# A change to a kernel

A Trainium2 kernel in Tile for eight cores. Each change is traced through the code before it is run; then its result is given, and at the end why.

## The inputs

From the reference program:

~~~python
kernel_name = 'mk_decoder_preln_d1_seqx_r4_139960'
~~~

The reference program's inputs, by name, type and shape, before any split over the cores:

~~~text
x: bfloat16 [8, 112, 512]
ctx_2048: bfloat16 [8, 375, 512]
L0_attn_W_K: bfloat16 [16, 128, 512]
L0_attn_W_Q: bfloat16 [16, 128, 512]
L0_attn_W_V: bfloat16 [16, 128, 512]
L0_attn_W_O: bfloat16 [512, 2048]
L0_xattn_Wq: bfloat16 [512, 512]
L0_xattn_Wk: bfloat16 [512, 512]
L0_xattn_Wv: bfloat16 [512, 512]
L0_ffn_gate_w: bfloat16 [8, 512]
L0_ffn_expert_gate: bfloat16 [8, 352, 512]
L0_ffn_expert_up: bfloat16 [8, 352, 512]
L0_ffn_expert_down: bfloat16 [8, 512, 352]
L0_ffn_shared_gate: bfloat16 [704, 512]
L0_ffn_shared_up: bfloat16 [704, 512]
L0_ffn_shared_down: bfloat16 [512, 704]
~~~

## The kernel

This version passes the check below. Parts that the changes do not touch are left out, as marked.

~~~python
from concourse import bass, mybir
from concourse.kernels.custom_comms.mesh import (
    tile_mesh_allgather_device,
    tile_mesh_alltoall_device,
)
from concourse.masks import make_identity
A = ("core_a", "core_b", "hbm")
BF = mybir.dt.bfloat16
F32 = mybir.dt.float32
U32 = mybir.dt.uint32
I32 = mybir.dt.int32
SEED = float(0x5F3759DF - 0x400000)
ACT = mybir.ActivationFunctionType
OP = mybir.AluOpType
AX = mybir.AxisListType
G8 = [list(range(8))]
PE_ = {mybir.EngineType.PE}
ALL3 = {mybir.EngineType.PE, mybir.EngineType.DVE, mybir.EngineType.Activation}
ALL4 = {mybir.EngineType.PE, mybir.EngineType.DVE, mybir.EngineType.Activation, mybir.EngineType.Pool}
T = 112
D = 512
M = 375
KT = 125
I = 352
CAP = 64
BOUND = 4.0
ISH = 88
NEG = -1.0e10 / 128.0**0.5
# ... lines 29 to 43 left out
def kernel(tc, ins, outs):
    nc = tc.nc
    V, S, P, TE = nc.vector, nc.scalar, nc.gpsimd, nc.tensor
    with tc.sbuf_pool(name="sb", bufs=1) as sb:
        def tl(shape, dt, name, tag=None, bufs=1):
            return sb.tile(shape, dt, name=name, tag=tag or name, bufs=bufs)
        n_ps = [0]
        cur = [None]
        def ptile(shape, dt, name, tag, bufs):
            n_ps[0] += 1
            return cur[0].tile(shape, dt, name=f"{name}_{n_ps[0]}", tag=tag, bufs=bufs)
        def pbk(shape, dt, name):
            return ptile(shape, dt, name, "bk", 8)
        n_st = [0]
        def st():
            n_st[0] += 1
            return f"s{n_st[0]}"
        n_ev = [0]
        def evac(out, in_, eng=None):
            if eng is None:
                eng = "v" if n_ev[0] % 2 == 0 else "s"
                n_ev[0] += 1
            if eng == "v":
                V.tensor_copy(out=out, in_=in_)
            else:
                S.copy(out=out, in_=in_)
        xb = tl([T, D], BF, "xb")
# ... lines 71 to 77 left out
        for i, k in enumerate(("q", "k", "v")):
            nc.sync.dma_start(out=xw_n[:, i, :], in_=ins[f"L0_xattn_W{k}"][:, :])
        ctx_n = tl([KT, 3, D], BF, "ctxn")
        nc.sync.dma_start(out=ctx_n[:], in_=ins["ctx_2048"][0].rearrange("(k p) d -> p k d", p=KT))
        wz = tl([128, D], BF, "wz")
        V.memset(wz[:].bitcast(F32), 0.0)
# ... lines 84 to 91 left out
        P.memset(warm[:], 0.0)
        S.activation(out=warm[:], in_=warm[:], func=ACT.Exp)
        kpad = tl([KT, 3, 32, 32], BF, "kpad")
        V.memset(kpad[:].rearrange("p k h d -> p (k h d)").bitcast(F32), 0.0)
        V.memset(kpad[:, :, :, 16:17], 1.0)
        vaug = tl([KT, 3, 32, 32], BF, "vaug")
        S.mul(out=vaug[:].rearrange("p k h d -> p (k h d)").bitcast(F32), in_=warm[0:KT, :].to_broadcast([KT, 1536]), mul=0.0)
        def rsqrt(y, hx, tmp):
            return [
                lambda: V.tensor_scalar(out=y.bitcast(I32), in0=hx.bitcast(I32), scalar1=-0.5, scalar2=SEED, op0=OP.mult, op1=OP.add),
                lambda: V.tensor_tensor(out=tmp, in0=y, in1=y, op=OP.mult),
                lambda: V.tensor_tensor(out=tmp, in0=tmp, in1=hx, op=OP.mult),
                lambda: V.scalar_tensor_tensor(out=tmp, in0=tmp, scalar=5.0 / 3.0, in1=tmp, op0=OP.subtract, op1=OP.mult),
                lambda: V.scalar_tensor_tensor(out=y, in0=tmp, scalar=1.25, in1=y, op0=OP.add, op1=OP.mult),
            ]
        A2A, AG = {"rearrange": "R P S F -> S P R F"}, {"repeat": "R p f -> S p R f"}
        def exchange(outs, n, stream=None):
            return tc.collective(replica_groups=G8, shared_outs=outs, sems=n, stream=stream or st())
        def send(cc, i, out, in_, kind):
            cc.wait_inc(cc.sems[i], cc.remote_dma_broadcast_einops(out, in_, remote_sem=cc.sems[i], **kind), acquire=[out])
        def layernorm(src, name, st=None):
            if st is None:
                st = tl([T, 6], F32, f"st{name}")
                V.bn_stats(out=st[:], in_=src)
# ... lines 116 to 124 left out
        def transpose_tokens(xn, name):
            pt = pbk([128, 4, T], BF, f"pt{name}")
            for c in range(4):
                TE.transpose(pt[:, c, :], xn[:, c * 128:(c + 1) * 128], ident[0:T, 0:T])
            xt = tl([128, 4, T], BF, f"xt{name}")
            V.tensor_copy(out=xt[:], in_=pt[:])
            return xt
        with tc.psum_pool(name="ps1", bufs=1) as ps1:
            cur[0] = ps1
            with tc.manual_schedule(engines=ALL4):
                pw = pbk([128, 512], F32, "pwz")
                def warm_up(n, first=False, last=False):
                    for i in range(n):
                        TE.matmul(pw[:], lhsT=wz[:, 0:128], rhs=wz[:], start=first and i == 0, stop=last and i == n - 1)
                warm_up(10, first=True)
                xn1, mv1 = layernorm(xb[:], "1")
                stw = tl([64, 6], F32, "stw")
# ... lines 142 to 147 left out
                def w_trans(i, eng):
                    pt = pbk([128, 4, 256], BF, "ptw")
                    for h in range(2):
                        for c in range(4):
                            TE.transpose(pt[:, c, h * 128:(h + 1) * 128], wqkv_n[i][:, h, c * 128:(c + 1) * 128], ident[:])
                    w = tl([128, 4, 256], BF, f"w{i}T")
                    evac(w[:], pt[:], eng)
                    wT.append(w)
# ... lines 156 to 170 left out
                def late(t, first, src, gate):
                    P.tensor_copy(out=first, in_=gate)
                    nc.sync.dma_start(out=t, in_=src)
# ... lines 174 to 190 left out
                iotas = tl([T, CAP], F32, "iotas")
                P.iota(iotas[:], pattern=[[1, CAP]], base=1, channel_multiplier=0, allow_small_or_imprecise_dtypes=True)
                ones = tl([128, 1], BF, "ones")
                P.memset(ones[:], 1.0)
                nbound = tl([KT, 1], F32, "nbound")
                P.memset(nbound[:], -BOUND)
                iota8 = tl([T, 8], F32, "iota8")
                P.iota(iota8[:], pattern=[[1, 8]], base=0, channel_multiplier=0, allow_small_or_imprecise_dtypes=True)
                warm_up(3, last=True)
                qT = tl([128, 2, 8 * T], BF, "qT")
                kT = tl([128, 2, 8 * T], BF, "kT")
                zT = tl([128, 2, 8, T], BF, "zT")
                zr = tl([128, 2, 8, T], BF, "zr")
                def a_qk(h):
                    for w, dst, sc in ((wT[0], qT, 128.0**-0.5), (wT[1], kT, None)):
                        for half in range(2):
# ... lines 207 to 215 left out
                            o = dst[:, h, half * 448:half * 448 + 448]
                            if sc is None:
                                evac(o, pp[:], "sv"[half])
                            elif half == 0:
                                S.mul(out=o, in_=pp[:], mul=sc)
                            else:
                                V.tensor_scalar_mul(out=o, in0=pp[:], scalar1=sc)
                def a_v():
                    for bp in range(4):
                        pp = pbk([T, 512], F32, "pv")
                        for j in range(2):
                            for c in range(4):
                                TE.matmul(pp[:, j * 256:j * 256 + 256], lhsT=xnTv[:, bp * 2 + j, c, :], rhs=wT[2][:, c, :], start=c == 0, stop=c == 3)
                        evac(vtok[:, bp * 2:bp * 2 + 2, :, 0:128], pp[:].rearrange("p (b h f) -> p b h f", b=2, h=2), "sv"[bp % 2])
                def sl(g, j):
                    a = (g % 2) * 4 + j
                    return slice(a * T, a * T + T)
                pes, zns = {}, {}
                rcs = tl([T, 16], F32, "rcs")
                def a_s2(g):
                    h = g // 2
                    pST = pbk([T, 4, T], F32, "pST")
                    for j in range(4):
                        TE.matmul(pST[:, j, :], lhsT=kT[:, h, sl(g, j)], rhs=qT[:, h, sl(g, j)], start=True, stop=False)
                        TE.matmul(pST[:, j, :], lhsT=mask[:], rhs=ident[0:T, 0:T], start=False, stop=True)
                    pe = tl([T, 4, T], BF, f"pe{g}", tag="pe", bufs=4)
                    S.activation(out=pe[:], in_=pST[:], func=ACT.Exp)
                    pes[g] = pe
                def a_s3(g):
                    h = g // 2
                    zn = tl([T, 4, 128], BF, f"zn{g}", tag="zn", bufs=4)
                    zns[g] = zn
                    for u in range(2):
                        pz = pbk([T, 2, 129], F32, "pz")
                        for i in range(2):
                            TE.matmul(pz[:, i, :], lhsT=pes[g][:, 2 * u + i, :], rhs=vtok[:, (g % 2) * 4 + 2 * u + i, h, :], start=True, stop=True)
                        rc = rcs[:, 4 * g + 2 * u:4 * g + 2 * u + 2]
                        V.reciprocal(out=rc, in_=pz[:, :, 128])
                        if u == 0:
                            V.tensor_tensor(out=zn[:, 0:2, :], in0=pz[:, :, 0:128], in1=rc.unsqueeze(2).to_broadcast([T, 2, 128]), op=OP.mult)
                        else:
                            for i in range(2):
                                S.mul(out=zn[:, 2 + i, :], in_=pz[:, i, 0:128], mul=rc[:, i:i + 1])
                def a_s4(g):
                    h = g // 2
                    pt = pbk([128, 4, T], BF, "ptz")
                    for j in range(4):
                        TE.transpose(pt[:, j, :], zns[g][:, j, :], ident[0:T, 0:T])
                    evac(zT[:, h, (g % 2) * 4:(g % 2) * 4 + 4, :], pt[:], "sv"[g % 2])
                a_qk(0)
                cT = tl([128, 4, 3, KT], BF, "cT")
                for k in range(3):
                    pt = pbk([128, 4, 128], BF, "ptc")
                    for c in range(4):
                        TE.transpose(pt[:, c, 0:KT], ctx_n[:, k, c * 128:(c + 1) * 128], ident[0:KT, 0:KT])
                    evac(cT[:, :, k, :], pt[:, :, 0:KT], "svs"[k])
                a_v()
                pt = pbk([128, 2, D], BF, "pto")
# ... lines 274 to 292 left out
                a_s3(1)
                kraw = tl([KT, 3, 32, 16], F32, "kraw", tag="xnT")
                sqk = tl([KT, 3, 32, 16], F32, "sqk")
                ssk = tl([KT, 3, 32], F32, "ssk")
                sskf = ssk[:].rearrange("p k h -> p (k h)")
                rk = tl([KT, 2, 96], F32, "rk")
                kTx = tl([128, 8, M], BF, "kTx")
                def kv_mm(k, w):
                    pp = pbk([KT, 512], F32, "pkv")
                    for c in range(4):
                        TE.matmul(pp[:].rearrange("p (r j) -> p r j", r=8), lhsT=cT[:, c, k, :], rhs=xwTv[:, :, 1 + w, c, :], start=c == 0, stop=c == 3)
                    return pp[:].rearrange("p (h d t) -> p h d t", h=16, t=2)
                def kv_out(k, w, kv, eng):
                    hs = slice(16 * w, 16 * w + 16)
                    evac(kraw[:, k, hs], kv[:, :, :, 0], eng)
                    evac(vaug[:, k, hs, 0:16], kv[:, :, :, 1], eng)
                def kv_proj(k):
                    kv_out(k, 0, kv_mm(k, 0), "s")
                    kv_out(k, 1, kv_mm(k, 1), "v")
                def k_square(k):
                    S.activation(out=sqk[:, k], in_=kraw[:, k], func=ACT.Square)
                def k_sum(k):
                    V.tensor_reduce(out=ssk[:, k, :], in_=sqk[:, k], axis=AX.X, op=OP.add)
                def k_norm(o):
                    y, hx, tmp = rk[:, 0, o], sskf[:, o], rk[:, 1, o]
                    V.tensor_scalar(out=hx, in0=hx, scalar1=16e-6, scalar2=0.5 / 2.25, op0=OP.add, op1=OP.mult)
                    return rsqrt(y, hx, tmp)
                def k_scale(k, h0, h1, eng=P):
                    eng.tensor_tensor(out=kpad[:, k, h0:h1, 0:16], in0=kraw[:, k, h0:h1], in1=rk[:, 0, k * 32 + h0:k * 32 + h1].unsqueeze(2).to_broadcast([KT, h1 - h0, 16]), op=OP.mult)
                def k_trans(k, g0, g1, pt=None):
                    pt = pbk([128, 8, 128], BF, "ptk") if pt is None else pt
                    for g in range(g0, g1):
                        TE.transpose(pt[:, g, 0:KT], kpad[:, k, 4 * g:4 * g + 4, :].rearrange("p h d -> p (h d)"), ident[0:KT, 0:KT])
                    return pt
                def k_move(k, g0, g1, eng, pt):
                    evac(kTx[:, g0:g1, k * KT:(k + 1) * KT], pt[:, g0:g1, 0:KT], eng)
            with exchange([zr[:]], 2, "z") as cc:
                with tc.manual_schedule(engines=ALL4):
# ... lines 331 to 336 left out
                    cl = tl([T, 16], F32, "cl")
                    V.tensor_scalar(out=cl[:], in0=rcs[:], scalar1=1e-30, scalar2=1e20, op0=OP.max, op1=OP.min)
                    ok = tl([T, 16], BF, "ok")
                    V.tensor_tensor(out=ok[:], in0=cl[:], in1=rcs[:], op=OP.is_equal)
# ... lines 341 to 345 left out
                    pk = pbk([1, 16], F32, "pok")
                    TE.matmul(pk[:], lhsT=ones[0:T, :], rhs=ok[:], start=True, stop=True)
                    nk = tl([1, 1], F32, "nk")
                    V.tensor_reduce(out=nk[:], in_=pk[:], axis=AX.X, op=OP.add)
                    sbad = tl([1, 1], I32, "sbad")
                    V.tensor_scalar(out=sbad[:], in0=nk[:], scalar1=16.0 * T, scalar2=None, op0=OP.not_equal)
# ... lines 352 to 370 left out
                    evac(sd_s[:], pt_d[:], "s")
                    pS = pbk([T, T], F32, "fS")
                    pST = pbk([T, T], F32, "fST")
                    pz = pbk([T, 129], F32, "fz")
                    pt = pbk([128, T], BF, "ftz")
                    kv20 = kv_mm(2, 0)
                    po = [pbk([T, 256], F32, "po") for _ in range(2)]
                    for a in range(2):
                        TE.matmul(po[a][:], lhsT=ident[0:T, 0:T], rhs=xb[:, 256 * a:256 * a + 256], start=True, stop=False)
                sbad_v = nc.values_load(sbad[0:1, 0:1], min_val=0, max_val=1)
                with tc.If(sbad_v > 0):
                    with tc.For_i(0, 8) as b:
                        fv = tl([T, 1, 2, 129], BF, "sfv")
                        nc.sync.dma_start(out=fv[:], in_=vtok[:, bass.ds(b, 1), :, :])
                        for h in range(2):
                            fq = tl([128, 1, T], BF, f"sfq{h}")
                            nc.sync.dma_start(out=fq[:], in_=qT[:, h:h + 1, bass.ds(b * T, T)])
                            fk = tl([128, 1, T], BF, f"sfk{h}")
                            nc.sync.dma_start(out=fk[:], in_=kT[:, h:h + 1, bass.ds(b * T, T)])
                            TE.matmul(pS[:], lhsT=fq[:, 0, :], rhs=fk[:, 0, :], start=True, stop=False)
                            TE.matmul(pS[:], lhsT=ident[0:T, 0:T], rhs=mask[:], start=False, stop=True)
                            ng = tl([T, 1], F32, f"sng{h}")
                            V.tensor_reduce(out=ng[:], in_=pS[:], axis=AX.X, op=OP.max, negate=True)
                            lm = tl([T, T], BF, f"slm{h}")
                            V.tensor_scalar(out=lm[:], in0=mask[:], scalar1=ng[:], scalar2=None, op0=OP.add)
                            TE.matmul(pST[:], lhsT=fk[:, 0, :], rhs=fq[:, 0, :], start=True, stop=False)
                            TE.matmul(pST[:], lhsT=lm[:], rhs=ident[0:T, 0:T], start=False, stop=True)
                            fpe = tl([T, T], BF, f"spe{h}")
                            S.activation(out=fpe[:], in_=pST[:], func=ACT.Exp)
                            TE.matmul(pz[:], lhsT=fpe[:], rhs=fv[:, 0, h, :], start=True, stop=True)
                            frc = tl([T, 1], F32, f"src{h}")
                            V.reciprocal(out=frc[:], in_=pz[:, 128:129])
# ... lines 403 to 411 left out
            with tc.manual_schedule(engines=ALL4):
# ... lines 413 to 416 left out
                me = nc.sync.partition_id()
                for i, k in enumerate(("gate", "up")):
                    w = ins[f"L0_ffn_expert_{k}"][bass.ds(me, 1), :, :]
                    late(eg_n[:, i, 0:2, :], eg_n[0:1, i, 0, 0:1], w[:, 0:256, :].rearrange("e (c p) d -> p (e c) d", p=128), zr[0:1, 1, 0, 0:1])
                    late(eg_n[0:96, i, 2, :], eg_n[0:1, i, 2, 0:1], w[:, 256:352, :].rearrange("e p d -> p (e d)"), zr[0:1, 1, 0, 0:1])
                ed_n = tl([128, 4, I], BF, "edn")
                late(ed_n[:], ed_n[0:1, 0, 0:1], ins["L0_ffn_expert_down"][bass.ds(me, 1), :, :].rearrange("e (c p) f -> p (e c) f", p=128), zr[0:1, 1, 0, 0:1])
                nm1 = tl([T, 1], F32, "nm1")
                V.tensor_scalar_mul(out=nm1[:], in0=mv1[:, 0:1], scalar1=-1.0)
                k_square(0)
                kv_out(1, 1, kv11, "v")
                kv_out(2, 0, kv20, "s")
                k_square(1)
                S.activation(out=sqk[:, 2, 0:16], in_=kraw[:, 2, 0:16], func=ACT.Square)
                k_sum(0)
                k_sum(1)
                V.tensor_reduce(out=ssk[:, 2, 0:16], in_=sqk[:, 2, 0:16], axis=AX.X, op=OP.add)
                for f in k_norm(slice(0, 80)):
                    f()
                k_scale(1, 0, 32)
                k_scale(2, 0, 16)
                x1 = tl([T, D], F32, "x1", tag="wQn")
                x1b = tl([T, D], BF, "x1b")
                xt2 = tl([128, 4, T], BF, "xt2")
                st2 = tl([T, 2, 6], F32, "st2")
                def out_proj(a, h):
                    for r in range(8):
                        TE.matmul(po[a][:], lhsT=zr[:, h, r, :], rhs=woTv[:, r, h, 256 * a:256 * a + 256], start=False, stop=h == 1 and r == 7)
                def x1_out(a):
                    ds_ = slice(256 * a, 256 * a + 256)
                    S.activation(out=x1b[:, ds_], in_=po[a][:], func=ACT.Identity, bias=nm1[:])
                    S.copy(out=x1[:, ds_], in_=po[a][:])
                def x1_trans(a):
                    pt = pbk([128, 2, T], BF, "pt2")
                    for c in range(2):
                        TE.transpose(pt[:, c, :], x1b[:, 256 * a + c * 128:256 * a + c * 128 + 128], ident[0:T, 0:T])
                    V.tensor_copy(out=xt2[:, 2 * a:2 * a + 2, :], in_=pt[:])
                    if a == 0:
                        k_scale(0, 0, 32, V)
                    V.bn_stats(out=st2[:, a, :], in_=x1b[:, 256 * a:256 * a + 256])
                def q_mm(u, cs):
                    for c in cs:
                        TE.matmul(pqb[u][:].rearrange("p (r j) -> p r j", r=4), lhsT=xt2[:, c, :], rhs=xwTv[:, 4 * u:4 * u + 4, 0, c, :], start=c == 0, stop=c == 3)
                out_proj(0, 0)
                out_proj(0, 1)
                out_proj(1, 0)
                x1_out(0)
                x1_trans(0)
                out_proj(1, 1)
                x1_out(1)
                pqb = [pbk([T, 256], F32, "pq") for _ in range(2)]
                pqs = [pq[:].rearrange("p (h d) -> p h d", h=16) for pq in pqb]
                pk0 = k_trans(0, 0, 8)
                x1_trans(1)
                q_mm(0, (0, 1))
                q_mm(1, (0, 1))
                q_mm(0, (2, 3))
                q_mm(1, (2, 3))
                k_move(0, 0, 8, "s", pk0)
                mv2 = tl([T, 2], F32, "mv2")
                V.bn_aggr(out=mv2[:], in_=st2[:].rearrange("p a f -> p (a f)"))
                e2 = tl([T, 1], F32, "e2")
                V.tensor_scalar(out=e2[:], in0=mv2[:, 1:2], scalar1=1e-5, scalar2=8e-6 / 36.0, op0=OP.add, op1=OP.mult)
                pk1 = k_trans(1, 0, 8)
                pk2 = k_trans(2, 0, 4)
                kv = kv_mm(2, 1)
                sq = tl([T, 32, 16], F32, "sqq", tag="wKn")
                ssq = tl([T, 32], F32, "ssq")
                rq = tl([T, 32], F32, "rq")
                rqt = tl([T, 32], F32, "rqt")
                qTx = tl([128, 8, T], BF, "qTx")
                def q_sum(u):
                    hs = slice(16 * u, 16 * u + 16)
                    V.tensor_reduce(out=ssq[:, hs], in_=sq[:, hs], axis=AX.X, op=OP.add)
                def q_norm(u):
                    hs = slice(16 * u, 16 * u + 16)
                    V.tensor_scalar(out=ssq[:, hs], in0=ssq[:, hs], scalar1=0.5 / 36.0, scalar2=e2[:], op0=OP.mult, op1=OP.add)
                    for f in rsqrt(rq[:, hs], ssq[:, hs], rqt[:, hs]):
                        f()
                    V.tensor_tensor(out=qpad[:, hs, 0:16], in0=pqs[u], in1=rq[:, hs].unsqueeze(2).to_broadcast([T, 16, 16]), op=OP.mult)
                def q_trans(u, pt):
                    for g in range(4):
                        TE.transpose(pt[:, g, :], qpad[:, 16 * u + 4 * g:16 * u + 4 * g + 4, :].rearrange("p h d -> p (h d)"), ident[0:T, 0:T])
                    return pt
                def q_move(u, pt):
                    evac(qTx[:, 4 * u:4 * u + 4, :], pt[:], "v")
                for u in range(2):
                    S.activation(out=sq[:, 16 * u:16 * u + 16], in_=pqs[u], func=ACT.Square)
                q_sum(0)
                q_norm(0)
                ptq = q_trans(0, pbk([128, 4, T], BF, "ptq"))
                q_sum(1)
                q_move(0, ptq)
                q_norm(1)
                sdT = tl([ISH, 8, D], BF, "sdT")
                tile_mesh_allgather_device(tc, sdT[:], sd_s[:], "R p f -> S p R f", replica_groups=G8, stream="z")
                k_move(1, 0, 8, "s", pk1)
                k_move(2, 0, 4, "s", pk2)
                kv_out(2, 1, kv, "s")
                x1c = tl([T, D], F32, "x1c", tag="won")
                P.tensor_scalar(out=x1c[:], in0=x1[:], scalar1=mv1[:, 0:1], scalar2=None, op0=OP.subtract)
        with tc.psum_pool(name="ps2", bufs=1, reuse_waits="tile") as ps2:
            cur[0] = ps2
            x2 = tl([T, D], F32, "x2", tag="wVn")
            st3 = tl([T, 2, 6], F32, "st3")
            def x_probs(kt_, q, bias, pe, u):
                pST = ptile([KT, 2, 512], F32, "xST", "xs", 2)
                for k in range(3):
                    for i2 in range(2):
                        i = 2 * u + i2
                        TE.matmul(pST[:, i2, k * T:(k + 1) * T], lhsT=kt_[32 * i:32 * i + 32, k * KT:(k + 1) * KT], rhs=q[32 * i:32 * i + 32, :], start=True, stop=True, tile_position=(32 * i, 0))
                S.activation(out=pe[:, 2 * u:2 * u + 2].rearrange("p i k t -> p i (k t)"), in_=pST[:, :, 0:3 * T], func=ACT.Exp, bias=bias)
            def x_values(va, pe):
                po = ptile([128, T], F32, "po", "po", 1)
                for k in range(3):
                    for i in range(4):
                        TE.matmul(po[32 * i:32 * i + 32, :], lhsT=va[:, k, i, :], rhs=pe[:, i, k, :], start=k == 0, stop=k == 2, tile_position=(0, 32 * i))
                ob = tl([128, T], BF, f"xob{n_ps[0]}", tag="xob", bufs=2)
                V.tensor_copy(out=ob[:], in_=po[:])
                return ob
            PIECE = ((0, 6), (6, 8))
            x2b = tl([T, D], BF, "x2b")
            def x_finish(n, pt):
                g0, g1 = PIECE[n]
                nh = 4 * (g1 - g0)
                ds_ = slice(g0 * 64, g1 * 64)
                p = pt[:, g0:g1, :].rearrange("p g (i d) -> p (g i) d", i=4)
                rc = tl([T, 24], F32, f"xrc{n}")
                at = tl([T, 24, 16], F32, f"xat{n}")
                af = at[:, 0:nh, :].rearrange("p h d -> p (h d)")
                eng = P if n == 0 else V
                return [
                    lambda: V.reciprocal(out=rc[:, 0:nh], in_=p[:, :, 16]),
                    lambda: V.tensor_tensor(out=at[:, 0:nh, :], in0=p[:, :, 0:16], in1=rc[:, 0:nh].unsqueeze(2).to_broadcast([T, nh, 16]), op=OP.mult),
                    lambda: V.tensor_tensor(out=x2b[:, ds_], in0=x1c[:, ds_], in1=af, op=OP.add),
                    lambda: eng.tensor_tensor(out=x2[:, ds_], in0=x1[:, ds_], in1=af, op=OP.add),
                    lambda: V.bn_stats(out=st3[:, n, :], in_=x2[:, ds_]),
                ]
            mv3 = tl([T, 2], F32, "mv3")
            rs3 = tl([T, 2], F32, "rs3")
            nmr = tl([T, 2], F32, "nmr")
            def ln3():
                V.bn_aggr(out=mv3[:], in_=st3[:].rearrange("p a f -> p (a f)"))
                V.tensor_scalar_add(out=rs3[:, 0:1], in0=mv3[:, 1:2], scalar1=1e-5)
                P.tensor_tensor(out=rs3[:, 1:2], in0=rs3[:, 0:1], in1=mhalf[:], op=OP.pow)
                P.tensor_scalar(out=nmr[:, 0:1], in0=mv3[:, 0:1], scalar1=rs3[:, 1:2], scalar2=-1.0, op0=OP.mult, op1=OP.mult)
            def route(pt, cs, xtr, eng):
                for c in cs:
                    TE.transpose(pt[:, c - cs[0], :], x2b[:, c * 128:(c + 1) * 128], ident[0:T, 0:T])
                evac(xtr[:, cs[0]:cs[-1] + 1, :], pt[:, 0:len(cs), :], eng)
            def route_mm(pl, xtr, cs):
                for c in cs:
                    for u in range(2):
                        TE.matmul(pl[:], lhsT=xtr[:, c, :], rhs=gwT[:, c, u, :], start=c == 0 and u == 0, stop=c == 3 and u == 1)
            CH = ((0, 128), (128, 128), (256, 96))
            egT = tl([128, 2, 4, I], BF, "egT")
            def eg_trans(i, cp):
                pt = pbk([128, 2, 512], BF, "pte") if cur[0] is not ps2 else ptile([128, 2, 2, 512], BF, "pte", "xs", 2)[:, 0]
                for cc in range(2):
                    c = cp * 2 + cc
                    for m, (o, n) in enumerate(CH):
                        TE.transpose(pt[:, cc, o:o + n], eg_n[0:n, i, m, c * 128:(c + 1) * 128], ident[0:n, 0:n])
                return pt
            def eg_evac(i, cp, pt):
                evac(egT[:, i, cp * 2:cp * 2 + 2, :], pt[:, :, 0:I], "s")
            ptx = ptile([T, 8, 128], BF, "ptx", "ptx", 1)
            xtr = tl([128, 4, T], BF, "xtr")
            with tc.manual_schedule(engines=ALL3):
                pes, obs = [], []
                def x_trans(g):
                    TE.transpose(ptx[:, g, :], obs[g][:], ident[:])
                def x_check():
                    pc = ptile([1, 2], F32, "pc", "fil", 1)
                    TE.matmul(pc[:], lhsT=ones[:], rhs=chk2[:], start=True, stop=True)
                    V.tensor_reduce(out=nok[:], in_=pc[:], axis=AX.X, op=OP.add)
                    V.tensor_scalar(out=xbad[:], in0=nok[:], scalar1=256.0, scalar2=None, op0=OP.not_equal)
                chk = tl([128, 2], F32, "chk")
                chk2 = tl([128, 2], BF, "chk2")
                V.memset(chk[:], 0.0)
                def x_norms(i):
                    y, hx, tmp, o = ((rk[:, 0, :], sskf, rk[:, 1, :], chk[0:KT, 0:1]), (rq[:], ssq[:], rqt[:], chk[0:T, 1:2]))[i]
                    V.scalar_tensor_tensor(out=tmp, in0=y, scalar=4.5, in1=y, op0=OP.mult, op1=OP.mult)
                    V.tensor_tensor(out=tmp, in0=tmp, in1=hx, op=OP.mult)
                    V.tensor_reduce(out=o, in_=tmp, axis=AX.X, op=OP.max)
                nok = tl([1, 1], F32, "nok")
                xbad = tl([1, 1], I32, "xbad")
                V.tensor_tensor(out=sqk[:, 2, 16:32], in0=kraw[:, 2, 16:32], in1=kraw[:, 2, 16:32], op=OP.mult)
                V.tensor_reduce(out=ssk[:, 2, 16:32], in_=sqk[:, 2, 16:32], axis=AX.X, op=OP.add)
                for g in range(8):
                    pes.append(tl([KT, 4, 3, T], BF, f"xpe{g}", tag="xpe", bufs=3))
                    x_probs(kTx[:, g, :], qTx[:, g, :], nbound[:], pes[g], 0)
                    if g >= 2:
                        x_trans(g - 2)
                    if g == 2:
                        q_move(1, q_trans(1, ptile([128, 4, T], BF, "ptq", "fil", 1)))
                    if g == 3:
                        k_move(2, 4, 8, "v", k_trans(2, 4, 8, ptile([128, 8, 128], BF, "ptk", "fil", 1)))
                    if g == 7:
                        fin0 = x_finish(0, ptx)
                        fin0[0]()
                        fin0[1]()
                    x_probs(kTx[:, g, :], qTx[:, g, :], nbound[:], pes[g], 1)
                    if g >= 1:
                        obs.append(x_values(vaug[:, :, 4 * g - 4:4 * g, :], pes[g - 1]))
                    if g == 1:
                        for f in k_norm(slice(80, 96)):
                            f()
                        k_scale(2, 16, 32, V)
                    if g == 4:
                        x_norms(0)
                    if g == 5:
                        x_norms(1)
                        V.tensor_scalar(out=chk2[:], in0=chk[:], scalar1=1.02, scalar2=None, op0=OP.is_le)
                    if g == 6:
                        x_check()
                fin0[2]()
                fin0[3]()
                x_trans(6)
                obs.append(x_values(vaug[:, :, 28:32, :], pes[7]))
                fin1 = x_finish(1, ptx)
                route(ptile([128, 3, T], BF, "ptr", "fil", 1), (0, 1, 2), xtr, "s")
                x_trans(7)
                fin0[4]()
                for f in fin1[0:3]:
                    f()
                eg_evac(0, 0, eg_trans(0, 0))
                eg_evac(0, 1, eg_trans(0, 1))
                route(ptile([128, 1, T], BF, "ptr", "po", 1), (3,), xtr, "v")
                fin1[3]()
                fin1[4]()
                ln3()
                pl = ptile([T, 8], F32, "pl", "fil", 1)
                route_mm(pl, xtr, range(4))
            xbad_v = nc.values_load(xbad[0:1, 0:1], min_val=0, max_val=1)
            with tc.If(xbad_v > 0):
                att = tl([T, 32, 16], F32, "att", tag="xnT")
                with tc.For_i(0, 8) as g:
                    fq = tl([128, 1, T], BF, "fq")
                    nc.sync.dma_start(out=fq[:], in_=qTx[:, bass.ds(g, 1), :])
                    fk = tl([128, 1, M], BF, "fk")
                    nc.sync.dma_start(out=fk[:], in_=kTx[:, bass.ds(g, 1), :])
                    fv = tl([KT, 3, 4, 32], BF, "fv")
                    nc.sync.dma_start(out=fv[:], in_=vaug[:, :, bass.ds(g * 4, 4), :])
                    fp = tl([T, 4, 32], BF, "fp")
                    nc.sync.dma_start(out=fp[:], in_=qpad[:, bass.ds(g * 4, 4), :])
                    for u in range(2):
                        pS = ptile([T, 2, 512], F32, "xS", "xs", 2)
                        for i2 in range(2):
                            i = u * 2 + i2
                            TE.matmul(pS[:, i2, 0:M], lhsT=fq[32 * i:32 * i + 32, 0, :], rhs=fk[32 * i:32 * i + 32, 0, :], start=True, stop=True, tile_position=(32 * i, 0))
                        V.tensor_reduce(out=fp[:, 2 * u:2 * u + 2, 16:17], in_=pS[:, :, 0:M], axis=AX.X, op=OP.max, negate=True)
                    pq2 = ptile([128, T], BF, "ptq2", "po", 1)
                    TE.transpose(pq2[:], fp[:].rearrange("p h d -> p (h d)"), ident[0:T, 0:T])
                    q2 = tl([128, T], BF, "q2")
                    S.copy(out=q2[:], in_=pq2[:])
                    pe = tl([KT, 4, 3, T], BF, "fpe", tag="xpe", bufs=3)
                    for u in range(2):
                        x_probs(fk[:, 0, :], q2, 0.0, pe, u)
                    pty = ptile([T, 4, 32], BF, "pty", "po", 1)
                    TE.transpose(pty[:].rearrange("p i d -> p (i d)"), x_values(fv[:], pe)[:], ident[:])
                    frc = tl([T, 4], F32, "frc")
                    V.reciprocal(out=frc[:], in_=pty[:, :, 16])
                    fa = tl([T, 4, 16], F32, "fa")
                    V.tensor_tensor(out=fa[:], in0=pty[:, :, 0:16], in1=frc[:].unsqueeze(2).to_broadcast([T, 4, 16]), op=OP.mult)
                    nc.sync.dma_start(out=att[:, bass.ds(g * 4, 4), :], in_=fa[:])
                V.tensor_tensor(out=x2[:], in0=x1[:], in1=att[:].rearrange("p h d -> p (h d)"), op=OP.add)
                V.tensor_tensor(out=x2b[:], in0=x1c[:], in1=att[:].rearrange("p h d -> p (h d)"), op=OP.add)
                for c in range(4):
                    route(ptile([128, 1, T], BF, "ptr", "po", 1), (c,), xtr, "v")
                route_mm(pl, xtr, range(4))
                for n, (g0, g1) in enumerate(PIECE):
                    V.bn_stats(out=st3[:, n, :], in_=x2[:, g0 * 64:g1 * 64])
                ln3()
            with tc.manual_schedule(engines=ALL3):
                m8 = tl([T, 8], F32, "m8")
                V.max(out=m8[:], in_=pl[:])
                sel = tl([T, 8], BF, "sel")
                V.tensor_scalar(out=sel[:], in0=pl[:], scalar1=m8[:, 1:2], scalar2=None, op0=OP.is_ge)
                i8 = tl([T, 8], U32, "i8")
                V.max_index(out=i8[:], in_max=m8[:], in_values=pl[:])
        with tc.psum_pool(name="ps3", bufs=1, reuse_waits="tile") as ps3:
            cur[0] = ps3
            with tc.manual_schedule(engines=ALL4):
                edT = tl([128, 3, D], BF, "edT")
                def ed_trans(m):
                    o, n = CH[m]
                    pt = pbk([128, D], BF, "pted")
                    for c in range(4):
                        TE.transpose(pt[0:n, c * 128:(c + 1) * 128], ed_n[:, c, o:o + n], ident[:])
                    return pt
                xn3 = tl([T, D], BF, "xn3")
                xn3_act = lambda: S.activation(out=xn3[:], in_=x2[:], func=ACT.Identity, bias=nmr[:, 0:1], scale=rs3[:, 1:2])
                pe10 = eg_trans(1, 0)
                eg_evac(1, 0, pe10)
                xn3_act()
                pw = pbk([128, 512], F32, "ppos")
                pp = pw[0:T, 0:8]
                warm_up(2, first=True, last=True)
                TE.matmul(pp, lhsT=tri[:], rhs=sel[:], start=True, stop=True)
                for m in range(2):
                    evac(edT[:, m, :], ed_trans(m)[:], "s")
                pt3 = pbk([128, 4, T], BF, "pt3")
                for c in range(4):
                    TE.transpose(pt3[:, c, :], xn3[:, c * 128:(c + 1) * 128], ident[0:T, 0:T])
                pds = [pbk([128, 512], F32, "pd") for _ in range(4)]
                slot = tl([T, 8], F32, "slot")
                V.tensor_tensor(out=slot[:], in0=pp, in1=sel[:], op=OP.mult)
                put = tl([T, 8, CAP], BF, "put")
                V.tensor_tensor(out=put[:], in0=iotas[:].unsqueeze(1).to_broadcast([T, 8, CAP]), in1=slot[:].unsqueeze(2).to_broadcast([T, 8, CAP]), op=OP.is_equal)
                V.tensor_scalar(out=nmr[:, 1:2], in0=m8[:, 0:1], scalar1=rs3[:, 1:2], scalar2=-1.0, op0=OP.mult, op1=OP.mult)
                ex = tl([T, 8], F32, "ex")
                den = tl([T, 1], F32, "den")
                S.activation(out=ex[:], in_=m8[:], func=ACT.Exp, bias=nmr[:, 1:2], scale=rs3[:, 1:2], accum_out=den[:])
                hsh = [tl([ISH, 4, T], BF, f"hsh{q}") for q in range(2)]
                shg = {}
                def shared_up(q, js):
                    if q not in shg:
                        shg[q] = [pbk([ISH, 448], F32, "psg") for _ in range(2)]
                    for j in js:
                        r = q * 4 + j
                        for w in range(2):
                            for c in range(4):
                                TE.matmul(shg[q][w][:, j * T:(j + 1) * T], lhsT=sgTv[:, r, c, w, :], rhs=xt3[:, c, :], start=c == 0, stop=c == 3)
                def shared_silu(q):
                    si = tl([ISH, 448], BF, f"ssi{q}")
                    S.activation(out=si[:], in_=shg[q][0][:], func=ACT.Silu)
                    return si
                def shared_mul(q, si):
                    V.tensor_tensor(out=hsh[q][:].rearrange("p r t -> p (r t)"), in0=shg[q][1][:], in1=si[:], op=OP.mult)
                xt3 = tl([128, 4, T], BF, "xt3")
                V.tensor_copy(out=xt3[:], in_=pt3[:])
                xs = tl([128, 2, 8, 2, CAP], BF, "xs", tag="zr")
                xr = tl([128, 2, 8, 2 * CAP], BF, "xr", tag="zT")
                with exchange([xr[:]], 2) as cc:
                    for c in range(4):
                        TE.matmul(pds[c][:], lhsT=xn3[:, c * 128:(c + 1) * 128], rhs=put[:].rearrange("p e s -> p (e s)"), start=True, stop=True)
                        evac(xs[:, c // 2, :, c % 2, :], pds[c][:].rearrange("p (e s) -> p e s", e=8), "vsvs"[c])
                        if c % 2:
                            send(cc, c // 2, xr[:, c // 2], xs[:, c // 2].rearrange("p e c s -> p e (c s)"), A2A)
                    eg_evac(1, 1, eg_trans(1, 1))
                    evac(edT[0:96, 2, :], ed_trans(2)[0:96, :], "s")
                xrv = xr[:].rearrange("p a r (c s) -> p r a c s", c=2)
                i8f = tl([T, 8], F32, "i8f")
                V.tensor_copy(out=i8f[:], in_=i8[:])
                hot0 = tl([T, 8], F32, "hot0")
                V.tensor_scalar(out=hot0[:], in0=iota8[:], scalar1=i8f[:, 0:1], scalar2=None, op0=OP.is_equal)
                rd = tl([T, 1], F32, "rd")
                V.reciprocal(out=rd[:], in_=den[:])
                pr = tl([T, 2], F32, "pr")
                V.tensor_scalar_mul(out=pr[:], in0=ex[:, 0:2], scalar1=rd[:])
                s2 = tl([T, 1], F32, "s2")
                V.tensor_scalar(out=s2[:], in0=pr[:, 0:1], scalar1=pr[:, 1:2], scalar2=1e-20, op0=OP.add, op1=OP.add)
                rs2 = tl([T, 1], F32, "rs2")
                V.reciprocal(out=rs2[:], in_=s2[:])
                wts = tl([T, 2], F32, "wts")
                V.tensor_scalar_mul(out=wts[:], in0=pr[:], scalar1=rs2[:])
                c0 = tl([T, 8], F32, "c0")
                V.tensor_scalar_mul(out=c0[:], in0=hot0[:], scalar1=wts[:, 0:1])
                c1 = tl([T, 8], F32, "c1")
                V.tensor_scalar(out=c1[:], in0=iota8[:], scalar1=i8f[:, 1:2], scalar2=wts[:, 1:2], op0=OP.is_equal, op1=OP.mult)
                cmb = tl([T, 8], F32, "cmb")
                V.tensor_tensor(out=cmb[:], in0=c0[:], in1=c1[:], op=OP.add)
                over = tl([T, 8], BF, "over")
# ... lines 780 to 788 left out
                for m, (o, n) in enumerate(CH):
# ... lines 790 to 793 left out
                    si = tl([128, 512], BF, f"esi{m}", tag="esi", bufs=2)
                    S.activation(out=si[0:n, :], in_=pg[0][0:n, :], func=ACT.Silu)
                    V.tensor_tensor(out=hT[0:n, m, :], in0=pg[1][0:n, :], in1=si[0:n, :], op=OP.mult)
                    if m == 1:
# ... lines 798 to 802 left out
                        po8 = pbk([1, 8], F32, "po8")
                        TE.matmul(po8[:], lhsT=ones[0:T, :], rhs=over[:], start=True, stop=True)
                        nov = tl([1, 1], F32, "nov")
                        V.tensor_reduce(out=nov[:], in_=po8[:], axis=AX.X, op=OP.add)
                        novi = tl([1, 1], I32, "novi")
                        V.tensor_scalar(out=novi[:], in0=nov[:], scalar1=0.5, scalar2=None, op0=OP.is_gt)
# ... lines 809 to 813 left out
                def down(c, ms):
                    for m in ms:
                        o, n = CH[m]
                        for r in range(8):
                            for dh in range(2):
                                d0 = c * 256 + dh * 128
                                TE.matmul(pys[c][r // 4][64 * dh:64 * dh + 64, r % 4, :], lhsT=hT[0:n, m, r * CAP:(r + 1) * CAP], rhs=edT[0:n, m, d0:d0 + 128], start=m == 0 and r % 4 == 0, stop=m == 2 and r % 4 == 3, tile_position=(0, 64 * dh))
                def y_send(cc, c):
                    evac(y[:, c, 0:4, :], pys[c][0][:], "v")
                    evac(y[:, c, 4:8, :], pys[c][1][:], "s")
                    send(cc, c, yr[:, c], y[:, c], A2A)
# ... lines 825 to 836 left out
                    def shared_down(c, q):
                        for dh in range(2):
                            d0 = c * 256 + dh * 128
                            for r in range(4):
                                TE.matmul(pf[c][dh][:], lhsT=hsh[q][:, r, :], rhs=sdT[:, 4 * q + r, d0:d0 + 128], start=q == 0 and r == 0, stop=q == 1 and r == 3)
# ... lines 842 to 844 left out
            with tc.If(nov_v > 0):
                wov2 = tl([T, 8], F32, "wov2")
                with tc.For_i(0, 8) as e:
                    nove_v = nc.values_load(nove[0:1, 0:1], min_val=0, max_val=1)
                    with tc.If(nove_v > 0):
# ... lines 850 to 872 left out
                        for m, (o, n) in enumerate(CH):
# ... lines 874 to 877 left out
                            si = tl([128, 512], BF, f"fsi{m}", tag="esi", bufs=2)
                            S.activation(out=si[0:n, 0:T], in_=pg[0:n, 0, :], func=ACT.Silu)
                            V.tensor_tensor(out=fh[0:n, m, :], in0=pg[0:n, 1, :], in1=si[0:n, 0:T], op=OP.mult)
                        pfx = fbf[0:T, :]
# ... lines 882 to 891 left out
            with tc.manual_schedule(engines=PE_), exchange([fin[:]], 2) as cc:
                for c in range(2):
                    if c == 1:
                        shared_down(1, 0)
                    for e in range(8):
                        for dh in range(2):
                            TE.matmul(pf[c][dh][:], lhsT=gat[64 * dh:64 * dh + 64, e, :], rhs=yr[64 * dh:64 * dh + 64, c, e, :], start=False, stop=False, tile_position=(64 * dh, 0))
                    shared_down(c, 1)
                    of = tl([T, 2, 128], BF, f"of{c}")
# ... lines 901 to 905 left out
~~~

## The check

Each version is built for the chip and then run in the instruction-level simulator with its race detector on. The run must end, and the outputs must be finite and agree with the reference within bounds. A version can fail by a data race, a semaphore race, a deadlock, NaN or inf, wrong values, a read of memory that it has not written, or a refusal by the build. The simulator fills memory that was never written with NaN and refuses most reads of bytes that still belong to an earlier tile. Tile gives a tile its slot at its first write; tiles of one tag take their slots in the order in which the code first writes them, while other ready work may be reordered; a deadlock over slots is found when the kernel is built.

## Change 1, to the kernel above

~~~diff
--- before.py
+++ after.py
@@ -519,13 +519,11 @@
             cur[0] = ps2
             x2 = tl([T, D], F32, "x2", tag="wVn")
             st3 = tl([T, 2, 6], F32, "st3")
-            def x_probs(kt_, q, bias, pe, u):
-                pST = ptile([KT, 2, 512], F32, "xST", "xs", 2)
-                for k in range(3):
-                    for i2 in range(2):
-                        i = 2 * u + i2
-                        TE.matmul(pST[:, i2, k * T:(k + 1) * T], lhsT=kt_[32 * i:32 * i + 32, k * KT:(k + 1) * KT], rhs=q[32 * i:32 * i + 32, :], start=True, stop=True, tile_position=(32 * i, 0))
-                S.activation(out=pe[:, 2 * u:2 * u + 2].rearrange("p i k t -> p i (k t)"), in_=pST[:, :, 0:3 * T], func=ACT.Exp, bias=bias)
+            def x_probs(kt_, q, bias, pe, k):
+                pST = ptile([KT, 4, 128], F32, "xST", "xs", 5)
+                for i in range(4):
+                    TE.matmul(pST[:, i, 0:T], lhsT=kt_[32 * i:32 * i + 32, k * KT:(k + 1) * KT], rhs=q[32 * i:32 * i + 32, :], start=True, stop=True, tile_position=(32 * i, 0))
+                S.activation(out=pe[:, :, k, :], in_=pST[:, :, 0:T], func=ACT.Exp, bias=bias)
             def x_values(va, pe):
                 po = ptile([128, T], F32, "po", "po", 1)
                 for k in range(3):
@@ -571,7 +569,7 @@
             CH = ((0, 128), (128, 128), (256, 96))
             egT = tl([128, 2, 4, I], BF, "egT")
             def eg_trans(i, cp):
-                pt = pbk([128, 2, 512], BF, "pte") if cur[0] is not ps2 else ptile([128, 2, 2, 512], BF, "pte", "xs", 2)[:, 0]
+                pt = pbk([128, 2, 512], BF, "pte") if cur[0] is not ps2 else ptile([128, 2, 512], BF, "pte", "xs", 5)
                 for cc in range(2):
                     c = cp * 2 + cc
                     for m, (o, n) in enumerate(CH):
@@ -616,6 +614,7 @@
                         fin0[0]()
                         fin0[1]()
                     x_probs(kTx[:, g, :], qTx[:, g, :], nbound[:], pes[g], 1)
+                    x_probs(kTx[:, g, :], qTx[:, g, :], nbound[:], pes[g], 2)
                     if g >= 1:
                         obs.append(x_values(vaug[:, :, 4 * g - 4:4 * g, :], pes[g - 1]))
                     if g == 1:
@@ -659,19 +658,17 @@
                     nc.sync.dma_start(out=fv[:], in_=vaug[:, :, bass.ds(g * 4, 4), :])
                     fp = tl([T, 4, 32], BF, "fp")
                     nc.sync.dma_start(out=fp[:], in_=qpad[:, bass.ds(g * 4, 4), :])
-                    for u in range(2):
-                        pS = ptile([T, 2, 512], F32, "xS", "xs", 2)
-                        for i2 in range(2):
-                            i = u * 2 + i2
-                            TE.matmul(pS[:, i2, 0:M], lhsT=fq[32 * i:32 * i + 32, 0, :], rhs=fk[32 * i:32 * i + 32, 0, :], start=True, stop=True, tile_position=(32 * i, 0))
-                        V.tensor_reduce(out=fp[:, 2 * u:2 * u + 2, 16:17], in_=pS[:, :, 0:M], axis=AX.X, op=OP.max, negate=True)
+                    for i in range(4):
+                        pS = ptile([T, 512], F32, "xS", "xs", 5)
+                        TE.matmul(pS[:, 0:M], lhsT=fq[32 * i:32 * i + 32, 0, :], rhs=fk[32 * i:32 * i + 32, 0, :], start=True, stop=True, tile_position=(32 * i, 0))
+                        V.tensor_reduce(out=fp[:, i, 16:17], in_=pS[:, 0:M], axis=AX.X, op=OP.max, negate=True)
                     pq2 = ptile([128, T], BF, "ptq2", "po", 1)
                     TE.transpose(pq2[:], fp[:].rearrange("p h d -> p (h d)"), ident[0:T, 0:T])
                     q2 = tl([128, T], BF, "q2")
                     S.copy(out=q2[:], in_=pq2[:])
                     pe = tl([KT, 4, 3, T], BF, "fpe", tag="xpe", bufs=3)
-                    for u in range(2):
-                        x_probs(fk[:, 0, :], q2, 0.0, pe, u)
+                    for k in range(3):
+                        x_probs(fk[:, 0, :], q2, 0.0, pe, k)
                     pty = ptile([T, 4, 32], BF, "pty", "po", 1)
                     TE.transpose(pty[:].rearrange("p i d -> p (i d)"), x_values(fv[:], pe)[:], ident[:])
                     frc = tl([T, 4], F32, "frc")
~~~

### Trace

1. The hunks in order.
 - `x_probs`: the last argument becomes `k`. The tile goes from `[KT, 2, 512]` F32, tag "xs" with 2 bufs, to `[KT, 4, 128]` F32, tag "xs" with 5 bufs. It holds four matmuls at `tile_position=(32 * i, 0)` and one Exp into `pe[:, :, k, :]`.
 - `eg_trans`: the ps2 branch takes `[128, 2, 512]` BF under "xs" with 5 bufs, without the trailing `[:, 0]`.
 - The g loop: a third `x_probs` call with 2 is added.
 - The fallback: `pS` becomes `[T, 512]` F32, one per `i`; the max goes to `fp[:, i, 16:17]`; `x_probs` runs over three `k`.

2. Does ps2 still fit in eight banks? The old "xs" tile was 2 × 512 × 4 = 4096 bytes, two banks, times 2 bufs = 4 banks. The new one is 4 × 128 × 4 = 2048 bytes, one bank, times 5 = 5 banks. The `eg_trans` tile is 2 × 512 × 2 = 2048 bytes and `pS` is 512 × 4 = 2048 bytes, one bank each. Tag "po" adds 1, "ptx" (8 × 128 × 2 = 2048 bytes) adds 1 and "fil" adds 1. The total is 5 + 3 = 8 banks, exactly full, so space holds.

3. Is every byte of `pe` written? For g = 0 the calls carry k = 0, 1, 2, where the first two were formerly u = 0, 1. Each Exp writes `[KT, 4, 112]` for one k from `pST[:, :, 0:T]`, also `[KT, 4, 112]`. Three calls cover 4 × 3 × 112. `x_values` for g - 1 reads `pe[:, i, k, :]` after all three calls of its own trip, so coverage is complete. Columns 112 to 127 of each `pST` block are neither written nor read.

4. Do the operands reach their data in time? At g = 3, `k_move(2, 4, 8, ...)` fills `kTx[:, 4:8, 250:375]` before the calls of g = 4. `q_move(1, ...)` at g = 2 fills `qTx[:, 4:8, :]` before g = 4. With k = 2 the slice is `250:375`, inside M = 375. The last trip, g = 7, has the same shapes. Nothing is read too early.

5. Could the slots of "xs" deadlock? Each `pST` is released by its Exp, and that Exp depends on its four matmuls and on a `pe` slot ("xpe", 3 bufs). The writer of `pes[3]` needs `pes[0]` released, and `x_values` reads `pes[0]` in trip 1. The first writes follow code order, and no cycle appears.

6. How do the matmuls meet in PSUM? In the old body, i = 2u + i2 wrote `pST[:, i2, ...]`, whose i2 stride is 512 × 4 = 2048 bytes, a whole bank. Row tile 32 * 2u therefore wrote one bank and row tile 32 * (2u + 1) the next. Within a bank, the three k matmuls all came from a single row tile.
 In the new body, trip g = 0, k = 0, all four write one tile:
 - i = 0, row tile 0, bytes 0 to 447
 - i = 1, row tile 32, bytes 512 to 959
 - i = 2, row tile 64, bytes 1024 to 1471
 - i = 3, row tile 96, bytes 1536 to 1983
 All of these lie in one 2048-byte bank, on partitions 0 to 124, so all four quadrants are shared.

7. Is anything ordering those four writes? The loop is `for i in range(4): TE.matmul(pST[:, i, 0:T], ..., tile_position=(32 * i, 0))`. All four sit on one engine, with no wait or other consumer between them; the Exp comes after all four. The Trainium skill's TensorE page states that matmuls in distinct row groups run concurrently, with starts about 4 ns apart. With N = 112 each streams for roughly 47 ns or more, so the four overlap. Starting and ending in program order does not separate the writes in time.

8. Does disjointness of columns close it? The Trainium skill's PSUM page says that different row tiles cannot access the same bank at the same time, that software must synchronise them, and that two TensorE writes from different row tiles of one tiling mode into one bank × quadrant raise the collision error, at four or more fp32 columns per matmul. Here there are 112 columns. Disjoint bytes do not help, because the hazard is per bank and quadrant. Tile leaves two TensorE instructions to queue order, and across row tiles that is not enough. The suspicion stands.

9. Do the `has_written` bits matter as well? Each matmul has `start=True, stop=True` and nothing accumulates, so a later clear of the bank's bits costs no data. This is not a second fault.

10. The other row-tiled writers. In the fallback, `pS` is one bank per `i`, so each row tile has its own bank there; its calls to `x_probs` repeat the pattern of step 6. `x_values` uses `tile_position=(0, 32 * i)`, which are column tiles on different quadrants, and the skill lets those share a bank. In the last phase, `pf[c][dh]` gives each row tile 64 * dh its own tile.

11. The remaining operands. `fp[:, i, 16:17]` is `[T, 1]` from a reduction of `[T, 375]` in PSUM, one tensor input, which VectorE may read. `eg_evac` reads `pt[:, :, 0:I]`, 2 × 352 of the 2 × 512. The transposes write `pt[:, cc, o:o + n]` with even counts 128, 128, 96. All are legal.

12. Weighing. Space, coverage, shapes and slot order close. Steps 6 to 8 do not: on the main path, in each of 24 calls, four row tiles write one bank with nothing between them, on every schedule, starting at the first `x_probs` of g = 0. The forecast is that a PSUM bank conflict among TensorE writes is reported there, ahead of any effect on values.

Verdict before the run: it fails with a data race (chance of passing: 6 in 100).

### Result

The version failed with a data race.

~~~text
concourse.bass_interp.WorkerRaceCondition: Worker process crashed during simulation: 1 (exit code 1), 2 (exit code 1), 3 (exit code 1), 4 (exit code 1), 5 (exit code 1), 7 (exit code 1), 8 (exit code 1)
Worker 1 raised bass_rust.PsumBankConflict: PSUM bank conflict (core 0): PE WRITE(xST_64_896) and the earlier PE WRITE(xST_64_896) both use PSUM bank 1, partitions 0-31, and nothing orders them: the earlier instruction is PE instruction #634 and engine PE is only synchronized with PE instructions through #632. PSUM collision: two Tensor Engine matmuls from different row tiles (stationary operands at SBUF partitions 0 and 32, tiling mode 32x128) write the same PSUM bank quadrant (partitions 0-124 and 0-124) without ordering. The PE array runs different row tiles of one tiling mode concurrently; [cut]
Prior Instruction I-897 :  PE Matmult wait:S[DVE_88]>=85 out=[dt.float32@xST_64_896_set:[[512, 125], [1, 112]]] in=[dt.bfloat16@qTx_834_set:[[896, 32], [1, 112]], dt.bfloat16@kTx_455_set:[[3000, 32], [1, 125]]] start_tensor_calc=True stop_tensor_calc=True tile_size=(32, 128) tile_position=(0, 0) ldweights=False  layer=timed_kernel
Current Instruction I-898 :  PE Matmult out=[dt.float32@xST_64_896_set+128:[[512, 125], [1, 112]]] in=[dt.bfloat16@qTx_834_set+28672:[[896, 32], [1, 112]], dt.bfloat16@kTx_455_set+96000:[[3000, 32], [1, 125]]] start_tensor_calc=True stop_tensor_calc=True tile_size=(32, 128) tile_position=(32, 0) ldweights=False  layer=timed_kernel
Prior Instruction Traceback:
File "kernel.py", line 605, in kernel
x_probs(kTx[:, g, :], qTx[:, g, :], nbound[:], pes[g], 0)
File "kernel.py", line 525, in x_probs
TE.matmul(pST[:, i, 0:T], lhsT=kt_[32 * i:32 * i + 32, k * KT:(k + 1) * KT], rhs=q[32 * i:32 * i + 32, :], start=True, stop=True, tile_position=(32 * i, 0))
Current Instruction Traceba
~~~

## Trying a fix

Steps 6 to 8 found this fault: PE instructions I-897 and I-898 are `i` = 0 and 1, row tiles (0, 0) and (32, 0), both in bank 1 of `xST_64_896`. Each one-bank tile needs a single head, holding its three `k` blocks.

~~~diff
--- before.py
+++ after.py
@@ -520,9 +520,9 @@
             x2 = tl([T, D], F32, "x2", tag="wVn")
             st3 = tl([T, 2, 6], F32, "st3")
-            def x_probs(kt_, q, bias, pe, k):
-                pST = ptile([KT, 4, 128], F32, "xST", "xs", 5)
-                for i in range(4):
-                    TE.matmul(pST[:, i, 0:T], lhsT=kt_[32 * i:32 * i + 32, k * KT:(k + 1) * KT], rhs=q[32 * i:32 * i + 32, :], start=True, stop=True, tile_position=(32 * i, 0))
-                S.activation(out=pe[:, :, k, :], in_=pST[:, :, 0:T], func=ACT.Exp, bias=bias)
+            def x_probs(kt_, q, bias, pe, i):
+                pST = ptile([KT, 512], F32, "xST", "xs", 5)
+                for k in range(3):
+                    TE.matmul(pST[:, k * T:(k + 1) * T], lhsT=kt_[32 * i:32 * i + 32, k * KT:(k + 1) * KT], rhs=q[32 * i:32 * i + 32, :], start=True, stop=True, tile_position=(32 * i, 0))
+                S.activation(out=pe[:, i].rearrange("p k t -> p (k t)"), in_=pST[:, 0:3 * T], func=ACT.Exp, bias=bias)
             def x_values(va, pe):
                 po = ptile([128, T], F32, "po", "po", 1)
@@ -616,4 +616,5 @@
                     x_probs(kTx[:, g, :], qTx[:, g, :], nbound[:], pes[g], 1)
                     x_probs(kTx[:, g, :], qTx[:, g, :], nbound[:], pes[g], 2)
+                    x_probs(kTx[:, g, :], qTx[:, g, :], nbound[:], pes[g], 3)
                     if g >= 1:
                         obs.append(x_values(vaug[:, :, 4 * g - 4:4 * g, :], pes[g - 1]))
@@ -668,6 +669,6 @@
                     S.copy(out=q2[:], in_=pq2[:])
                     pe = tl([KT, 4, 3, T], BF, "fpe", tag="xpe", bufs=3)
-                    for k in range(3):
-                        x_probs(fk[:, 0, :], q2, 0.0, pe, k)
+                    for i in range(4):
+                        x_probs(fk[:, 0, :], q2, 0.0, pe, i)
                     pty = ptile([T, 4, 32], BF, "pty", "po", 1)
                     TE.transpose(pty[:].rearrange("p i d -> p (i d)"), x_values(fv[:], pe)[:], ident[:])
~~~

Each "xs" tile now receives one row tile only, and a reused bank waits for the Exp that followed its earlier matmuls. Three blocks of 112 fp32 columns take 1344 of 2048 bytes; the total stays 5 + 3 = 8 banks. Four calls per group, in both paths, write all of `pe`. The remaining risk is a second fault in the rotation of five slots or in the fallback, and neither shows one. Chance of passing: 90 in 100.

The patched version passed the check.

The run confirms that the conflict is gone with one row tile per "xs" tile, five slots and eight banks; the patched version was not run on a chip. The patch cures the fault and adds no wait between row tiles. It gives up the grouping by `k`: one Exp now covers one head, four per group instead of three. The pass does not show that the fallback under `tc.If(xbad_v > 0)` was taken.

## Why change 1 failed

The rule comes from the message and from the Trainium skill's PSUM page: different row tiles may not access one bank at the same time, and disjoint columns do not help. In the passing kernel `[KT, 2, 512]` gave each `i2` its own bank, so the matmuls in a bank shared one row tile. A chip would be harmed too: the page measured error 1004. This kernel on a chip is not run.

The trace in hindsight. The forecast was right. Step 6 decided it, and steps 7 and 8 closed off queue order and disjoint columns as protection. Recounted, these hold: 5 + 3 = 8 banks; bytes 0-447, 512-959, 1024-1471 and 1536-1983; 8 × 3 = 24 main-path calls; 112 columns at 2.4 GHz give about 47 ns. The report agrees with step 7: the first reported pair is row tiles 0 and 32 in the call with k = 0. Steps 2 and 5 on banks and slots fit the failing run, which reached the simulator, and the patched version, which keeps the five slots and passed. The coverage by `k` in step 3 stays untested, because the patched version covers `pe` by head.

To carry over. When a change regroups row-tiled matmuls (`tile_position=(32 * i, 0)`) or changes the PSUM tiles that they write, compute the bank of each output and check that unordered matmuls of different row tiles of one tiling mode do not share a bank and quadrant, even in disjoint columns.
